# A change to a kernel

A Trainium2 kernel in raw Bass. Each change is traced through the code before it is run; then its result is given, and at the end why.

## The inputs

From the reference program:

~~~python
kernel_name = 'mk_perceiver_d2_seqx_r8_5f9300'
~~~

The reference program's inputs, by name, type and shape:

~~~text
x: float32 [2, 128, 256]
ctx_2048: float32 [2, 2048, 256]
L0_xattn_Wq: float32 [256, 256]
L0_xattn_Wk: float32 [256, 256]
L0_xattn_Wv: float32 [256, 256]
L0_attn_w_q: float32 [256, 2048]
L0_attn_b_q: float32 [2048]
L0_attn_w_k: float32 [256, 2048]
L0_attn_b_k: float32 [2048]
L0_attn_w_v: float32 [256, 2048]
L0_attn_b_v: float32 [2048]
L0_attn_w_o: float32 [2048, 256]
L0_attn_b_o: float32 [256]
L0_ffn_w1: float32 [682, 256]
L0_ffn_w3: float32 [682, 256]
L0_ffn_w2: float32 [256, 682]
L1_xattn_decay: float32 []
L1_xattn_W_in: float32 [256, 256]
L1_xattn_b_in: float32 [256]
L1_xattn_W_out: float32 [256, 256]
L1_xattn_b_out: float32 [256]
L1_xattn_gamma: float32 [256]
L1_xattn_beta: float32 [256]
L1_attn_W_mem: float32 [256, 288]
L1_attn_conv_k: float32 [4, 1, 288]
L1_attn_W_q: float32 [256, 512]
L1_attn_theta: float32 [1, 1, 32, 8, 8]
L1_attn_decay_slopes: float32 [28]
L1_attn_anchor_slopes: float32 [4]
L1_attn_score_scale: float32 [32]
L1_attn_W_re: float32 [32, 8, 48]
L1_attn_W_im: float32 [32, 8, 48]
L1_attn_norm_scale: float32 [1, 1, 32, 8]
L1_attn_W_out: float32 [768, 256]
L1_ffn_gate_w: float32 [16, 256]
L1_ffn_expert_gate_up: float32 [16, 352, 256]
L1_ffn_expert_down: float32 [16, 256, 176]
L1_ffn_shared_gate_up: float32 [1408, 256]
L1_ffn_shared_down: float32 [256, 704]
L1_ffn_shared_gate_vec: float32 [1, 256]
~~~

## The kernel

This version passes the check below. Parts that the changes do not touch are left out, as marked.

~~~python
from contextlib import ExitStack
import math
import concourse.bass as bass
from concourse import mybir
F32 = mybir.dt.float32
F16 = mybir.dt.float16
F32R = mybir.dt.float32r
U32 = mybir.dt.uint32
ALU = mybir.AluOpType
ACT = mybir.ActivationFunctionType
AX_X = mybir.AxisListType.X
P = 128
B, L, D = 2, 128, 256
KT = D // P
M = 2048
MB = M // P
NB = B * MB
XH, XD = 32, 8
GROUPS = XH // 4
SUBS = 4
ACC_BANKS = (7, 5)
CTX_SLOTS = V_SLOTS = P_SLOTS = 4
VP = 34
# ... lines 24 to 32 left out
SHARED = 4
UNITS = E + SHARED
ORDER = tuple(range(E, UNITS)) + tuple(range(E))
DT = 28
# ... lines 37 to 42 stand in the diff
        sems = {}
        def sem(name):
            if name not in sems:
                sems[name] = ctx.enter_context(nc.semaphore(name))
            return sems[name]
        def sb(name, shape, dt=F32):
            return ctx.enter_context(nc.sbuf_tensor("sb_" + name, shape, dt))
        ps = ctx.enter_context(nc.psum_tensor("ps", [P, 8, 512], F32))
        x = sb("x", [P, B, D])
        xn = sb("xn", [P, B, D])
# ... lines 53 to 57 left out
        id32 = sb("id32", [P, P])
        id16 = sb("id16", [P, P], F16)
# ... lines 60 to 63 left out
        w_xq = w_x[:, 0:KT * D].rearrange("p (k n) -> p k n", k=KT)
        w_xkv = w_x[:, KT * D:].rearrange("p (k n) -> p k n", k=KT)
# ... lines 66 to 80 left out
        decay = sb("decay", [P, 1])
# ... lines 82 to 90 left out
        geo = w_q4[:].rearrange("p k n -> p (k n)")
        accs = theta[:, 1024:2048].rearrange("p (b n) -> p b n", b=B)
        qraw = theta[:, 1024:1536].rearrange("p (b n) -> p b n", b=B)
        qpack = theta[:, 0:1024].bitcast(F16).rearrange("p (b n) -> p b n", b=B)
        qsq = theta[:, 1536:2048].rearrange("p (b n) -> p b n", b=B)
        qms = sb("qms", [P, B, XH])
        qrs = sb("qrs", [P, B, XH])
# ... lines 98 to 106 left out
        kraw = cut(o, 512).rearrange("p (s n) -> p s n", s=2); o += 512
# ... lines 108 to 110 left out
        kT = cut(o, 1024).bitcast(F16).rearrange("p (s g m) -> p s g m", s=2, g=GROUPS); o += 1024
        v_sb = cut(o, V_SLOTS * 16 * VP).rearrange("p (s h c) -> p s h c", s=V_SLOTS, h=16); o += V_SLOTS * 16 * VP
        probs = cut(o, 4096).rearrange("p (s a g n) -> p s a g n", s=4, a=2, g=4); o += 4096
        ksq = big[:, 12288:12800].rearrange("p (s n) -> p s n", s=2)
        kn = big[:, 12800:13056]
        kpack = big[:, 13056:14080].bitcast(F16).rearrange("p (s n) -> p s n", s=2)
        qT_x = w_ri[:].rearrange("p c t n -> p (c t n)")[:, 0:1024].bitcast(F16).rearrange(
            "p (b g n) -> p b g n", b=B, g=GROUPS)
        zer = cut(o, 256).bitcast(F16); o += 256
        rden = cut(o, 64).rearrange("p (b h) -> p b h", b=B); o += 64
        below = big[:, 13824:13824 + FCHUNK // 2].bitcast(F16)
        w_abs = big[:, 12288:12288 + HT_FFN * D]
        fsc = sb("fsc", [P, 12])
        w_tern = [big[:, 12288 + w * 768:12288 + (w + 1) * 768].bitcast(F16) for w in range(2)] + [
            w_ffn[:, 0, 0:768].bitcast(F16)]
        assert o <= ARENA, o
        dec = sb("dec", [P, 4])
        gprod = sb("gprod", [P, KT, P])
# ... lines 129 to 135 stand in the diff
        pw = sb("pw", [P, B, 32])
        logw = sb("logw", [P, 6, 32])
        iden = sb("iden", [P, B, 32])
        qkv_loads = [("w_attn", w_qkv[:, n, k], io[f"w_{c}"][:, k]) for n, c in enumerate("qkv") for k in range(KT)]
        loads = qkv_loads + [
            ("w_attn", w_o[:, 0:8], io["w_o"][:, 0:8]), ("w_attn", w_o[:, 8:16], io["w_o"][:, 8:16]),
            ("w_attn", b_qkv[:], io["b_qkv"]), ("w_attn", b_o[:], io["b_o"]),
            ("w_attn", mask[:], io["mask"]),
            ("w_ffn", w_ffn[:, 0], io["w_ffn"][:, 0]), ("w_ffn", w_ffn[:, 1], io["w_ffn"][:, 1]),
            ("w_ffn", w_ffn[:, 2], io["w_ffn"][:, 2]),
            ("w_sum", w_in[:], io["w_in"]), ("w_sum", w_out1[:], io["w_out1"]),
            ("w_sum", b_in[:], io["b_in"]), ("w_sum", vecs[:], io["vecs"]),
            ("w_phase", w_mem[:], io["w_mem"]), ("w_phase", w_conv[:], io["w_conv"]),
            ("w_phase", w_nrm[:], io["w_nrm"]), ("w_phase", small[:, 0:3], io["small"]),
            ("w_phase", tri[:], io["tri"]),
            ("w_moe", w_rt[:], io["w_rt"]), ("w_moe", iota[:], io["iota"]),
# ... lines 152 to 154 left out
            loaded[name] = loaded.get(name, 0) + 16
        block = ctx.enter_context(nc.Block())
        LN_OF = {"xattn": 0, "attn": 1, "ffn": 2, "summary": 3, "summary2": 4, "phase": 5, "moe": 6}
        WARM = {0: 20, 1: 24, 2: 24, 5: 75, 6: 24}
# ... lines 159 to 167 stand in the diff
                sp.dma_start(ctxT[:, s], io["ctx"][s]).then_inc(sem(f"ctx_loaded{s}"), 16)
            rest = list(loads)
            for m in range(CTX_SLOTS, NB):
                sp.wait_ge(sem("ctx_weighted"), m - CTX_SLOTS + 1)
                sp.dma_start(ctxT[:, m % CTX_SLOTS], io["ctx"][m]).then_inc(sem(f"ctx_loaded{m % CTX_SLOTS}"), 16)
                if rest:
# ... lines 174 to 180 stand in the diff
            sp.dma_start(w_out2, io["w_out2"]).then_inc(sem("late_loaded"), 16)
            sp.wait_ge(sem("acc_transposed"), B)
            sp.dma_start(theta[:], io["theta"]).then_inc(sem("late_loaded"), 16)
            sp.wait_ge(sem("qk_projected"), AH)
            sp.wait_ge(sem("v_projected"), AH // 2)
            for k in range(KT):
                if k:
                    sp.wait_ge(sem("h_projected"), HT_FFN)
                sp.dma_start(w_gu[:, k], io["w_gu"][k]).then_inc(sem("gu_loaded"), 16)
            sp.wait_ge(sem("y_gated"), 3 * B)
            sp.wait_ge(sem("last_y_gated"), B)
            sp.dma_start(w_down, io["w_down"]).then_inc(sem("down_loaded"), 16)
            sp.wait_ge(sem("x_final"), B)
            sp.dma_start(io["out"].rearrange("b l d -> l b d"), x[:]).then_inc(sem("stored"), 16)
            sp.wait_ge(sem("stored"), 16)
# ... lines 196 to 208 left out
        xf_half = cut(2560, 512).bitcast(F16).rearrange("p (c k n) -> p c k n", c=2, k=KT)
# ... lines 210 to 242 left out
        def layer_norm(dve, k, add=None, src=x, normed=True, apart=False):
            def normalise(b):
                dve.wait_ge(sem("ln_rstd"), B * k + b + 1)
                nc.vector.tensor_scalar(xn[:, b], src[:, b], mv[:, b, 0:1], rstd[:, b:b + 1], ALU.subtract,
                                        ALU.mult).then_inc(sem("ln_normed"), 1)
# ... lines 248 to 258 left out
        def ln_copy(dve, n, bank):
            dve.wait_ge(sem("ln_transposed"), n + 1)
            nc.vector.tensor_copy(xnT[:, :, :, 3:], ps[:, bank].rearrange("p (k b l) -> p k b l", k=KT, b=B)
                                  ).then_inc(sem("xnT_ready"), 1)
        def split_x(dve, half, bank, name):
            t = ps[:, bank].rearrange("p (k n) -> p k n", k=KT)
            high = half[:, 0] if half.dtype == F16 else half[:, 0].bitcast(F32)
            nc.vector.tensor_copy(half[:, 0], t).then_inc(sem(name + "_high"), 1)
            dve.wait_ge(sem(name + "_high"), 1)
            nc.vector.tensor_tensor(half[:, 1], t, high, ALU.subtract).then_inc(sem(name + "_low"), 1)
        def ln_rstd(act, k, batch=None):
            for b in range(B) if batch is None else (batch,):
# ... lines 271 to 273 left out
                nc.scalar.activation(rstd[:, b:b + 1], lnv[:, b:b + 1], ACT.Exp, scale=-0.5).then_inc(sem("ln_rstd"), 1)
        def keep_warm(n, bank):
            o = ones[:].bitcast(F16)
            for _ in range(n):
                nc.tensor.matmul(ps[:, bank, 0:256], o[:, 0:P], o, start=True, stop=True)
        def ln_transpose(pe, k, bank):
# ... lines 280 to 284 left out
            for b in range(B):
                pe.wait_ge(sem("ln_normed"), B * (k - (k > LN_OF["summary2"])) + b + 1)
                for kt in range(KT):
                    i = nc.tensor.transpose(ps[:, bank, (kt * B + b) * P:(kt * B + b + 1) * P],
# ... lines 289 to 383 left out
        def head_high(act, i):
            if i >= 2:
                act.wait_ge(sem("qk_projected"), i - 1)
            for w in range(2):
                nc.scalar.copy(qk_half[:, i % 2, 0, w], head_weights(i)[:, w]).then_inc(sem("qk_high"), 1)
        def value_weights(g):
            return w_qkv[:, 2, :, g * 256:(g + 1) * 256]
        def values_high(act, g):
            if g:
                act.wait_ge(sem("v_projected"), g)
            nc.scalar.copy(wv_half[:, 0], value_weights(g)).then_inc(sem("wv_high"), 1)
        def pool_attention(pool):
            def head_low(i):
                pool.wait_ge(sem("qk_high"), 2 * (i + 1))
                for w in range(2):
                    ins = nc.gpsimd.tensor_tensor(qk_half[:, i % 2, 1, w], head_weights(i)[:, w],
                                                  qk_half[:, i % 2, 0, w].bitcast(F32), ALU.subtract)
                ins.then_inc(sem("qk_low"), 1)
            def values_low(g):
                pool.wait_ge(sem("wv_high"), g + 1)
                nc.gpsimd.tensor_tensor(wv_half[:, 1], value_weights(g), wv_half[:, 0].bitcast(F32), ALU.subtract
# ... lines 405 to 412 left out
        def scalar_attention(act):
            act.wait_ge(sem("w_attn"), loaded["w_attn"])
            act.wait_ge(sem("kv_projected"), NB)
# ... lines 416 to 423 left out
            nc.scalar.activation(logw[:, 1], logw[:, 0], ACT.Exp, scale=-1.0).then_inc(sem("slope_step"), 1)
# ... lines 425 to 431 left out
            def take_values(g):
# ... lines 433 to 435 left out
                nc.scalar.copy(v_at[:, g % 4].rearrange("p b n -> p (b n)"), ps[:, 2]).then_inc(sem("v_copied"), 1)
            for i in range(AH + 2):
# ... lines 438 to 440 left out
                if 0 <= h < AH:
# ... lines 442 to 444 left out
                    for b in range(B):
                        nc.scalar.activation(p_at[:, h % 2, b], s_at[:, h % 2, b], ACT.Exp,
# ... lines 447 to 449 left out
                if 0 <= h < AH:
# ... lines 451 to 453 left out
                    nc.scalar.copy(pT_at[:, h % 2], ps[:, 4, 0:256].rearrange("p (b n) -> p b n", b=B)
# ... lines 455 to 459 left out
        def vector_attention(dve, add_previous):
# ... lines 461 to 466 left out
            def ternary(w, s):
# ... lines 468 to 471 left out
                V.scalar_tensor_tensor(w_tern[w][:, n], w_ffn[:, w, n], fsc[:, w + 6:w + 7], below, ALU.is_gt,
                                       ALU.subtract).then_inc(sem("ffn_ternary"), 1)
            for i in range(AH + 3):
                h = i - 2
                if 0 <= h < AH:
                    dve.wait_ge(sem("p_exp"), 2 * (h + 1))
                    step(dve, V.reciprocal(st_at[:, h % 2, 2], st_at[:, h % 2, 1]))
                    V.tensor_tensor(p_at[:, h % 2], p_at[:, h % 2],
                                    st_at[:, h % 2, 2, :, None].to_broadcast([P, B, L]), ALU.mult
                                    ).then_inc(sem("p_normed"), 1)
                if i < AH:
# ... lines 483 to 485 left out
                    V.tensor_scalar(qT[:, i % 2], ps[:, i % 2, 0:256], b_qkv[:, 0, i:i + 1], AD ** -0.5, ALU.add,
                                    ALU.mult).then_inc(sem("qk_taken"), 1)
# ... lines 488 to 490 left out
                if 0 <= h < AH:
# ... lines 492 to 494 left out
                    V.tensor_tensor(s_at[:, h % 2], ps[:, 3, 0:256].rearrange("p (b n) -> p b n", b=B),
                                    mask[:, None, :].to_broadcast([P, B, L]), ALU.add).then_inc(sem("s_masked"), 1)
                    dve.wait_ge(sem("s_masked"), h + 1)
                    V.tensor_reduce(st_at[:, h % 2, 0], s_at[:, h % 2], AX_X, ALU.max, negate=True
                                    ).then_inc(sem("s_negmax"), 1)
                h = i - 3
                if 0 <= h < AH:
                    dve.wait_ge(sem("o_summed"), h + 1)
                    V.tensor_scalar(oT_at[:, h], ps[:, 5, 0:256], b_qkv[:, 2, h:h + 1], None, ALU.add
# ... lines 504 to 510 stand in the diff
                    dve.wait_ge(sem("state_summed"), 1)
                    V.tensor_copy(state[:, 0:11], ps[:, 6, 0:11]).then_inc(sem("state_read"), 1)
                    dve.wait_ge(sem("state_read"), 1)
                    V.tensor_scalar(fsc[:, 3:6], state[:, 8:11], 1.0 / (HID * D), None, ALU.mult).then_inc(sem("ffn_scaled"), 1)
                    step(dve, V.tensor_scalar(bg[:], b_in[:], gsum[:, 0:1], None, ALU.mult))
                    dve.wait_ge(sem("ffn_scaled"), 1)
                    step(dve, V.tensor_scalar(fsc[:, 6:9], fsc[:, 3:6], 0.5, None, ALU.mult))
                    step(dve, V.tensor_scalar(fsc[:, 9:12], fsc[:, 3:6], -0.5, None, ALU.mult))
                    for et in range(KT):
                        step(dve, V.tensor_scalar(smean[:, et], state[:, et * B:et * B + B], bg[:, et:et + 1], 1.0 / M,
                                                  ALU.add, ALU.mult))
                    V.tensor_copy(smb, smean[:, :, :, None].to_broadcast([P, KT, B, P])).then_inc(sem("state_taken"), 1)
                if 6 <= i < 18:
                    ternary(*divmod(i - 6, 4))
                if i == AH // 2:
# ... lines 526 to 528 left out
                    step(dve, V.tensor_tensor(logw[:, 5], logw[:, 4], small[:, 2], ALU.mult))
                    for b in range(B):
                        step(dve, V.tensor_tensor(x[:, b], x[:, b], b_o[:], ALU.add))
                if i == AH + 1:
                    dve.wait_ge(sem("summary_ready"), 1)
                    step(dve, V.tensor_tensor(sumo, ps[:, 2].rearrange("p (b n) -> p b n", b=B),
                                              vecs[:, 0:1, :].to_broadcast([P, B, D]), ALU.add))
# ... lines 536 to 564 left out
        def scalar_ffn(act):
# ... lines 566 to 569 left out
            nc.scalar.copy(w2_tern, w_tern[2]).then_inc(sem("w2_ready"), 1)
            for j in range(HT_FFN + 1):
                if j < HT_FFN:
# ... lines 573 to 575 left out
                    nc.scalar.activation(silu_f[:, j % 2], ps[:, 1 + j % 4, 0:256], ACT.Silu, scale=fsc[:, 3:4]
                                         ).then_inc(sem("h_gated"), 1)
                t = j - 1
                if t >= 0:
# ... lines 580 to 582 left out
                    nc.scalar.copy(g_half[:, t % 4, 0], gT[:, t]).then_inc(sem("g_high"), 1)
        def vector_ffn(dve, add_previous):
# ... lines 585 to 588 left out
            for j in range(HT_FFN + 1):
                if j < HT_FFN:
                    dve.wait_ge(sem("h_gated"), j + 1)
                    V.scalar_tensor_tensor(gT[:, j], ps[:, 1 + j % 4, 256:512], fsc[:, 4:5], silu_f[:, j % 2], ALU.mult,
                                           ALU.mult).then_inc(sem("g_ready"), 1)
                t = j - 1
                if t >= 0:
                    dve.wait_ge(sem("g_high"), t + 1)
                    V.tensor_tensor(g_half[:, t % 4, 1], gT[:, t], g_half[:, t % 4, 0].bitcast(F32), ALU.subtract
                                    ).then_inc(sem("g_split"), 1)
            dve.wait_ge(sem("g_used"), HT_FFN)
            def add(b):
                step(dve, V.scalar_tensor_tensor(x[:, b], ps[:, 5 + b, 0:D], fsc[:, 5:6], x[:, b], ALU.mult, ALU.add))
            return add
        def vector_summary(dve, add_previous):
            V = nc.vector
            layer_norm(dve, LN_OF["summary"], add_previous)
            def add_summary(b):
                dve.wait_ge(sem("ln_normed"), B * LN_OF["summary"] + b + 1)
                step(dve, V.tensor_tensor(xn[:, b], xn[:, b], sumo[:, b], ALU.add))
            layer_norm(dve, LN_OF["summary2"], add_summary, xn, normed=False)
            def add(b):
                step(dve, V.scalar_tensor_tensor(xn[:, b], xn[:, b], mv[:, b, 0:1], vecs[:, 1], ALU.subtract, ALU.mult))
                dve.wait_ge(sem("ln_rstd"), B * LN_OF["summary2"] + b + 1)
                dve.wait_ge(sem("beta_added"), b + 1)
                step(dve, V.scalar_tensor_tensor(x[:, b], xn[:, b], rstd[:, b:b + 1], x[:, b], ALU.mult, ALU.add))
# ... lines 615 to 700 left out
        def vector_phase(dve, add_previous):
# ... lines 702 to 713 left out
            def fraction(kq):
                s = kq % 2
                V.tensor_tensor(frac[:, s], turns[:, s], frac[:, s], ALU.subtract).then_inc(sem("frac_ready"), 1)
# ... lines 717 to 735 left out
            V.tensor_tensor(pw[:], pw[:], logw[:, 5:6, :].to_broadcast([P, B, 32]), ALU.add).then_inc(sem("logp_ready"), 1)
# ... lines 737 to 751 left out
            for j in range(FT):
# ... lines 753 to 758 left out
                for c in range(2):
                    V.tensor_tensor(pa[:, j % 3, c], ps[:, 1 + j % 2].rearrange("p (c n) -> p c n", c=2),
                                    qf[kq][:, 2 * c:2 * c + 2], ALU.mult).then_inc(sem("state_used"), 1)
# ... lines 762 to 778 left out
            for b in range(B):
                V.tensor_tensor(yv[:, b, 576:768].rearrange("p (k n) -> p k n", n=24), ysc[:, 1, b, :, 0:24], ysg[1][:, b],
                                ALU.mult).then_inc(sem("last_y_gated"), 1)
# ... lines 782 to 787 left out
        def scalar_phase(act):
            ln_rstd(act, LN_OF["phase"])
            act.wait_ge(sem("logp_ready"), 1)
            nc.scalar.activation(pw[:], pw[:], ACT.Exp).then_inc(sem("pw_ready"), 1)
            def waves(kq):
# ... lines 793 to 799 left out
                nc.scalar.activation(cs[:, s, 1], frac[:, s], ACT.Sin, scale=TWO_PI).then_inc(sem("sin_ready"), 1)
# ... lines 801 to 810 left out
            def take_queries(kq):
                act.wait_ge(sem("q4_projected"), kq + 1)
                nc.scalar.copy(qf[kq][:, 0:2], ps[:, 3 + kq].rearrange("p (c n) -> p c n", c=2)).then_inc(sem("q4_taken"), 1)
                nc.scalar.activation(qf[kq][:, 2], ps[:, 3 + kq, 256:512], ACT.Copy, scale=-1.0).then_inc(sem("q4_taken"), 1)
                nc.scalar.copy(qf[kq][:, 3], ps[:, 3 + kq, 0:256]).then_inc(sem("q4_taken"), 1)
# ... lines 816 to 827 left out
        def pool_phase(pool):
            G = nc.gpsimd
# ... lines 830 to 836 left out
            def gate_y(kq):
                pool.wait_ge(sem("y_silu"), kq + 1)
                for b in range(B):
                    G.tensor_tensor(yv[:, b, kq * 192:kq * 192 + 192].rearrange("p (k n) -> p k n", n=24),
                                    ysc[:, kq % 2, b, :, 0:24], ysg[kq % 2][:, b], ALU.mult).then_inc(sem("y_gated"), 1)
# ... lines 842 to 929 left out
        def unit_high(act, u):
            if u >= 2:
                act.wait_ge(sem("gu_projected"), B * (u - 1))
            nc.scalar.copy(gu_half[:, u % 2, 0], unit_weights(u)).then_inc(sem("gu_high"), 1)
        def pool_experts(pool):
            for u in range(UNITS):
                pool.wait_ge(sem("gu_high"), u + 1)
                nc.gpsimd.tensor_tensor(gu_half[:, u % 2, 1], unit_weights(u),
                                        gu_half[:, u % 2, 0].bitcast(F32), ALU.subtract).then_inc(sem("gu_low"), 1)
        def scalar_experts(act):
# ... lines 940 to 944 left out
            nc.scalar.activation(ex[:, :, 16:17], lg[:, :, 16:17], ACT.Exp, scale=-1.0).then_inc(sem("shared_exp"), 1)
            act.wait_ge(sem("lg_shifted"), 1)
            nc.scalar.activation(ex[:, :, 0:16], ex[:, :, 0:16], ACT.Exp).then_inc(sem("routes_exp"), 1)
# ... lines 948 to 964 left out
        def take_H(act, n):
# ... lines 966 to 968 left out
            if PAIRS[n] + 2 < DT:
                nc.scalar.copy(HT[:, n % 4].rearrange("p t b n -> p (t b n)"), ps[:, 6 + n % 2]).then_inc(sem("HT_taken"), 1)
            else:
                w = UNITS * EI - (DT - 1) * P
                nc.scalar.copy(HT[:, n % 4, 0].rearrange("p b n -> p (b n)"), ps[:, 6 + n % 2, 0:256]
                               ).then_inc(sem("HT_last"), 1)
                nc.scalar.copy(HT[0:w, n % 4, 1].rearrange("p b n -> p (b n)"), ps[0:w, 6 + n % 2, 256:512]
                               ).then_inc(sem("HT_taken"), 1)
        def vector_experts(dve, add_previous):
            V = nc.vector
            layer_norm(dve, LN_OF["moe"], add_previous)
            ln_copy(dve, 4, 0)
# ... lines 981 to 984 left out
            step(dve, V.tensor_reduce(lmax, lg[:, :, 0:16], AX_X, ALU.max))
            V.tensor_tensor(ex[:, :, 0:16], lg[:, :, 0:16], lmax[:, :, None].to_broadcast([P, B, 16]), ALU.subtract
# ... lines 987 to 990 left out
            step(dve, V.tensor_copy(cw[:, :, E:UNITS], ex[:, :, 16:17].to_broadcast([P, B, SHARED])))
# ... lines 992 to 994 left out
            for k in range(B * UNITS):
                u, b = ORDER[k // B], k % B
                dve.wait_ge(sem("g_gated"), k + 1)
                V.scalar_tensor_tensor(H[:, b, u * EI:(u + 1) * EI], ps[:, 2 + k % 4, EI:2 * EI], cw[:, b, u:u + 1],
                                       esg[:, k % 4], ALU.mult, ALU.mult).then_inc(sem("h_ready"), 1)
# ... lines 1000 to 1004 left out
                if k == 2:
                    step(dve, V.tensor_copy(topf, topi))
                    step(dve, V.tensor_tensor(eq, iota[:, None, None, :].to_broadcast([P, B, TOPK, E]),
                                              topf[:, :, 0:TOPK, None].to_broadcast([P, B, TOPK, E]), ALU.is_equal))
                if k == 3:
                    step(dve, V.tensor_reduce(msk, eq.rearrange("p b k n -> p b n k"), AX_X, ALU.add))
                    step(dve, V.tensor_tensor(msk, msk, ex[:, :, 0:16], ALU.mult))
                if k == 4:
                    step(dve, V.tensor_reduce(cws, msk, AX_X, ALU.add))
                    step(dve, V.reciprocal(cws, cws))
                if k == 5:
                    step(dve, V.tensor_tensor(cw[:, :, 0:E], msk, cws[:, :, None].to_broadcast([P, B, E]), ALU.mult))
# ... lines 1017 to 1029 left out
        def pool_rest(pool):
            G = nc.gpsimd
# ... lines 1032 to 1034 left out
            for c in range(2):
                G.tensor_tensor(w_ri[:, c], w_ri[:, c], w_nrm[:, :, None].to_broadcast([P, FT, 96]), ALU.mult
# ... lines 1037 to 1039 left out
            for kt in range(KT):
                for w in range(CONV):
                    G.tensor_tensor(w_cm[:, kt, w], w_mem[:, kt], w_conv[:, w], ALU.mult).then_inc(sem("w_cm_ready"), 1)
            for b in range(B):
                pool.wait_ge(sem("ln_normed"), B * LN_OF["summary"] + b + 1)
                G.tensor_tensor(x[:, b], x[:, b], vecs[:, 2], ALU.add).then_inc(sem("beta_added"), 1)
# ... lines 1046 to 1048 left out
        def _(dve):
            V = nc.vector
            V.memset(ones[:], 1.0).then_inc(sem("ones_set"), 1)
            V.memset(zer, 0.0).then_inc(sem("zeros_set"), 1)
            V.memset(xnT[:, :, :, 0:3], 0.0)
            V.memset(v_sb, 0.0).then_inc(sem("v_cleared"), 1)
# ... lines 1055 to 1063 stand in the diff
                step(dve, V.reciprocal(dec[:, 2:3], dec[:, 1:2]))
            def decay_weights(t):
                first = geo[:, t * P - 1:t * P] if t else 0.0
                V.tensor_tensor_scan(geo[:, t * P:(t + 1) * P], dec[:, 2:3].to_broadcast([P, P]),
# ... lines 1068 to 1073 stand in the diff
                                ).then_inc(sem("q_meansq"), 1)
            def norm_q(b):
                dve.wait_ge(sem("q_rstd"), b + 1)
                step(dve, V.tensor_tensor(xn[:, b].rearrange("p (h d) -> p h d", d=XD),
                                          qraw[:, b].rearrange("p (h d) -> p h d", d=XD),
                                          qrs[:, b, :, None].to_broadcast([P, XH, XD]), ALU.mult))
            def pack_q(b):
                qn = xn[:, b]
                pack = qpack[:, b].rearrange("p (h s r d) -> p h s r d", s=2, r=2, d=XD)
                qn3 = qn.rearrange("p (h d) -> p h d", d=XD)
# ... lines 1084 to 1093 stand in the diff
            def take_v(t):
                if t >= V_SLOTS:
                    dve.wait_ge(sem("pv_done"), SUBS * (t - V_SLOTS + 1))
                for r in range(2):
                    i = V.tensor_copy(v_sb[:, t % V_SLOTS, :, 25 * r:25 * r + 8],
                                      ps[:, 7, 256 + 128 * r:384 + 128 * r].rearrange("p (h d) -> p h d", d=XD))
                i.then_inc(sem("kv_taken"), 1)
            def mean_squares(t):
                dve.wait_ge(sem("k_squared"), t + 1)
                V.tensor_reduce(kms[:, t % 2], ksq[:, t % 2].rearrange("p (h d) -> p h d", d=XD), AX_X, ALU.add
                                ).then_inc(sem("k_meansq"), 1)
            def pack_keys(t):
                dve.wait_ge(sem("k_rstd"), t + 1)
                knb = kn.rearrange("p (h d) -> p h d", d=XD)
                V.tensor_tensor(knb, kraw[:, t % 2].rearrange("p (h d) -> p h d", d=XD),
                                krs[:, t % 2, :, None].to_broadcast([P, XH, XD]), ALU.mult
# ... lines 1110 to 1113 left out
                pack = kpack[:, t % 2].rearrange("p (h s r d) -> p h s r d", s=2, r=2, d=XD)
                V.tensor_copy(pack[:, :, 0, 0], knb).then_inc(sem("k_high"), 1)
                dve.wait_ge(sem("k_high"), t + 1)
                V.tensor_tensor(pack[:, :, 0, 1], knb, pack[:, :, 0, 0], ALU.subtract).then_inc(sem("k_low"), 1)
# ... lines 1118 to 1120 left out
            def take_keys(t):
# ... lines 1122 to 1124 left out
                V.tensor_copy(kT[:, t % 2], ps[:, 7 if t else 5].bitcast(F16).rearrange("p (g m) -> p g m", g=GROUPS)
                              ).then_inc(sem("k_ready"), 1)
            def take_acc(b):
                dve.wait_ge(sem("pv_done"), SUBS * MB * (b + 1))
# ... lines 1129 to 1171 stand in the diff
                dve.wait_ge(sem("acc_transposed"), b + 1)
                t = ps[:, ACC_BANKS[b]].rearrange("p (j g r c) -> p j g r c", j=4, g=4, r=2)
                step(dve, V.reciprocal(rden[:, b].rearrange("p (h o) -> p h o", o=1),
                                       ps[:, ACC_BANKS[b]].rearrange("p (h c) -> p h c", c=16)[:, :, 8:9]))
                rd = rden[:, b].rearrange("p (j g r) -> p j g r", j=4, g=4)
                heads = xn[:, b].rearrange("p (r g j d) -> p r j g d", r=2, g=4, j=4)
                for r in range(2):
                    i = V.tensor_tensor(heads[:, r], t[:, :, :, r, 0:8],
                                        rd[:, :, :, r, None].to_broadcast([P, 4, 4, XD]), ALU.mult)
                i.then_inc(sem("heads_taken"), 1)
                dve.wait_ge(sem("heads_taken"), b + 1)
                step(dve, V.tensor_tensor(x[:, b], x[:, b], xn[:, b], ALU.add))
            vector_rest(dve, add_context)
        @block.gpsimd
        def _(pool):
            G = nc.gpsimd
            def square_keys(t):
                pool.wait_ge(sem("k_taken"), t + 1)
                G.tensor_tensor(ksq[:, t % 2], kraw[:, t % 2], kraw[:, t % 2], ALU.mult).then_inc(sem("k_squared"), 1)
            def split_context(t):
                pool.wait_ge(sem(f"ctx_loaded{t % CTX_SLOTS}"), 16 * (t // CTX_SLOTS + 1))
                if t >= 2:
                    pool.wait_ge(sem("kv_projected"), t - 1)
                G.tensor_copy(ctx_half[:, t % 2, 0], ctxT[:, t % CTX_SLOTS]).then_inc(sem("ctx_high"), 1)
                pool.wait_ge(sem("ctx_high"), t + 1)
                G.tensor_tensor(ctx_half[:, t % 2, 1], ctxT[:, t % CTX_SLOTS], ctx_half[:, t % 2, 0].bitcast(F32),
                                ALU.subtract).then_inc(sem("ctx_split"), 1)
            def weigh_context(t):
                pool.wait_ge(sem("geo_ready"), min(t + 1, MB))
                g = geo[:, None, (t % MB) * P:(t % MB + 1) * P].to_broadcast([P, KT, P])
                if t % MB == 0:
                    G.tensor_tensor(uacc[:, t // MB], ctxT[:, t % CTX_SLOTS], g, ALU.mult).then_inc(sem("ctx_weighted"), 1)
                    return
                pool.wait_ge(sem("ctx_weighted"), t)
# ... lines 1206 to 1251 stand in the diff
                nc.scalar.copy(qraw[:, b], ps[:, 1 + b, 0:256]).then_inc(sem("q_copied"), 1)
            def q_rstd(b):
                act.wait_ge(sem("q_meansq"), b + 1)
                nc.scalar.activation(qrs[:, b], qms[:, b], ACT.Ln, bias=1e-6, scale=1.0 / XD).then_inc(sem("q_log"), 1)
                act.wait_ge(sem("q_log"), b + 1)
# ... lines 1257 to 1271 stand in the diff
                act.wait_ge(sem("k_log"), t + 1)
                nc.scalar.activation(krs[:, t % 2], kln, ACT.Exp, scale=-0.5).then_inc(sem("k_rstd"), 1)
            def exps(n):
                act.wait_ge(sem("scores_done"), n // 2 + 1)
                if n >= P_SLOTS:
                    act.wait_ge(sem("pv_done"), n - P_SLOTS + 1)
# ... lines 1278 to 1296 stand in the diff
            T = nc.tensor
            def project(t):
# ... lines 1299 to 1304 stand in the diff
                    if t == 0 and n != 1:
                        pe.wait_ge(sem(("wkv_high", None, "wkv_split")[n]), 1)
                    for kt in range(KT):
                        i = T.matmul(ps[:, 7], ctx_half[:, t % 2, c, kt], wkv_half[:, d, kt], start=(n + kt == 0),
                                     stop=(n == 2 and kt == KT - 1))
                i.then_inc(sem("kv_projected"), 1)
            def turn_keys(t):
# ... lines 1312 to 1319 stand in the diff
                        i = T.transpose(out[r:r + 32, g * P:(g + 1) * P], kpack[:, t % 2, g * P + r:g * P + r + 32], id16[:])
                i.then_inc(sem("k_transposed"), 1)
            def turn_queries(b, bank):
                for g in range(GROUPS):
                    i = T.transpose(ps[:, bank].bitcast(F16)[:, g * P:(g + 1) * P], qpack[:, b, g * P:(g + 1) * P], id16[:])
                i.then_inc(sem("q_transposed"), 1)
            def scores(p):
                t, half = p // 2, p % 2
                pe.wait_ge(sem("k_ready"), t + 1)
                if p:
                    pe.wait_ge(sem("exp_done"), 2 * p - 1)
                for gg in range(4):
                    for j in range(4):
                        rows, n = slice(32 * j, 32 * j + 32), 2 * p + j // 2
                        i = T.matmul(ps[:, 2 * (n % 3) + j % 2, gg * P:(gg + 1) * P], kT[rows, t % 2, 4 * half + gg],
                                     qT_x[rows, t // MB, 4 * half + gg], start=True, stop=True)
                i.then_inc(sem("scores_done"), 1)
            def values(n):
                t, half = n // SUBS, n % SUBS // 2
                pe.wait_ge(sem("exp_done"), n + 1)
                head = slice(0, 9) if half == 0 else slice(9, VP)
                m = head.stop - head.start
                for a in range(2):
                    j = 2 * (n % 2) + a
                    for gg in range(4):
                        i = T.matmul(ps[32 * gg:32 * gg + m, 6, j * P:(j + 1) * P], v_sb[:, t % V_SLOTS, 4 * gg + j, head],
                                     probs[:, n % P_SLOTS, a, gg], start=False, stop=False, skip_group_check=True)
                i.then_inc(sem("pv_done"), 1)
            def turn_acc(b):
                for j in range(4):
                    if j % 2 == 0:
                        pe.wait_ge(sem("acc_taken"), 2 * b + j // 2 + 1)
                    i = T.transpose(ps[:, ACC_BANKS[b], j * P:(j + 1) * P], accs[:, b, j * P:(j + 1) * P], id32[:])
                i.then_inc(sem("acc_transposed"), 1)
            def open_acc():
# ... lines 1355 to 1361 stand in the diff
            pe.wait_ge(sem("wq_loaded"), 16)
            for b in range(B):
                for kt in range(KT):
                    i = T.matmul(ps[:, 1 + b, 0:256], xnT[:, kt, b, 3:], w_xq[:, kt], start=(kt == 0), stop=(kt == KT - 1))
# ... lines 1366 to 1375 left out
            turn_queries(0, 4)
            keep_warm(4, 0)
            turn_keys(0)
            pe.wait_ge(sem("q_ready"), 1)
            pe.wait_ge(sem("q_copied"), 2)
            for t in range(NB):
                scores(2 * t)
                if t == 0:
                    project(2)
                    scores(1)
                    values(0)
                    turn_keys(1)
                    project(3)
# ... lines 1389 to 1398 stand in the diff
                    turn_acc(0)
                scores(2 * t + 1)
                values(SUBS * t - 1)
                if t == MB:
                    project(t + 3)
# ... lines 1404 to 1411 stand in the diff
            turn_acc(1)
            tensor_rest(pe)
def layout(inputs):
    import numpy as np
# ... lines 1416 to 1424 left out
    c = f["ctx_2048"][:, ::-1].reshape(B, MB, P, KT, P)
    A["ctx"] = c.transpose(0, 1, 4, 3, 2).reshape(NB, P, KT, P)
    A["w_xq"] = tiles(f["L0_xattn_Wq"].T)
    kv = np.concatenate([f["L0_xattn_Wk"], f["L0_xattn_Wv"]])
    A["w_xkv"] = tiles(np.concatenate([kv[0::2], kv[1::2]]).T)
# ... lines 1430 to 1437 left out
    A["decay"] = rows(f["L1_xattn_decay"].reshape(1))
# ... lines 1439 to 1465 left out
    A["id32"] = np.eye(P, dtype=np.float32)
# ... lines 1467 to 1471 left out
def kernel(**inputs):
# ... lines 1473 to 1475 left out
    io, arrays = {}, {}
    for name, a in layout(inputs).items():
        arrays[f"in_{name}"] = a
        io[name] = nc.dram_tensor(f"in_{name}", a.shape, mybir.dt.from_np(a.dtype), kind="ExternalInput").ap()
    io["out"] = nc.dram_tensor("out", (B, L, D), F32, kind="ExternalOutput").ap()
    build_program(nc, io)
    return run_bass_kernel_spmd(nc, [arrays], core_ids=[0]).results[0]["out"]
~~~

## The check

Each version is built for the chip and then run in the instruction-level simulator with its race detector on. The run must end, and the outputs must be finite and agree with the reference within bounds. A version can fail by a data race, a semaphore race, a deadlock, NaN or inf, wrong values, a read of memory that it has not written, or a refusal by the build. The simulator fills memory that was never written with NaN and refuses most reads of bytes that still belong to an earlier tile.

## Change 1, to the kernel above

~~~diff
--- before.py
+++ after.py
@@ -37,6 +37,8 @@
 TWO_PI = 2.0 * math.pi
 ARENA = 9792
 ROUND_MAGIC = 1.5 * 2.0 ** 23
+ACT_VALUES = (1, 2, 3, 4)
+TURN_AT = 13
 def build_program(nc, io):
     ctx = ExitStack()
     with ctx:
@@ -129,7 +131,7 @@
         uacc = sb("uacc", [P, B, KT, P])
         usum = sb("usum", [P, KT, B])
         gsum = sb("gsum", [P, 1])
-        gsums = sb("gsums", [P, 4])
+        gsums = sb("gsums", [P, MB])
         state = sb("state", [P, 16])
         smean = sb("smean", [P, KT, B])
         bg = sb("bg", [P, KT])
@@ -159,9 +161,10 @@
         @block.sync
         def _(sp):
             sp.dma_start(x[:], io["x"].rearrange("b l d -> l b d")).then_inc(sem("x_loaded"), 16)
-            sp.dma_start(id32[:], io["id32"]).then_inc(sem("x_loaded"), 16)
+            sp.dma_start(id32[:], io["id32"]).then_inc(sem("id32_loaded"), 16)
+            sp.dma_start(w_xkv, io["w_xkv"]).then_inc(sem("wkv_loaded"), 16)
+            sp.dma_start(w_xq, io["w_xq"]).then_inc(sem("wq_loaded"), 16)
             sp.dma_start(ctxT[:, 0], io["ctx"][0]).then_inc(sem("ctx_loaded0"), 16)
-            sp.dma_start(decay[:], io["decay"]).then_inc(sem("decay_loaded"), 16)
             sp.dma_start(ctxT[:, 1], io["ctx"][1]).then_inc(sem("ctx_loaded1"), 16)
             sp.dma_start(id16[:], io["id16"]).then_inc(sem("id16_loaded"), 16)
             for s in range(2, CTX_SLOTS):
@@ -174,7 +177,7 @@
                     name, dst, src = rest.pop(0)
                     sp.dma_start(dst, src).then_inc(sem(name), 16)
             sp.wait_ge(sem("ctx_weighted"), NB)
-            sp.wait_ge(sem("geo_summed"), 4)
+            sp.wait_ge(sem("geo_summed"), MB)
             sp.dma_start(w_q4[:], io["w_q4"]).then_inc(sem("late_loaded"), 16)
             sp.wait_ge(sem("scores_done"), 2 * NB)
             sp.dma_start(w_ri[:], io["w_ri"]).then_inc(sem("w_ri_loaded"), 16)
@@ -504,7 +507,7 @@
                                     ).then_inc(sem("o_taken"), 1)
                 if i == 1:
                     dve.wait_ge(sem("ctx_weighted"), NB)
-                    dve.wait_ge(sem("geo_summed"), 4)
+                    dve.wait_ge(sem("geo_summed"), MB)
                     V.tensor_reduce(gsum[:], gsums[:], AX_X, ALU.add).then_inc(sem("u_ready"), 1)
                     V.tensor_reduce(usum[:].rearrange("p k b -> p b k"), uacc[:], AX_X, ALU.add).then_inc(sem("u_ready"), 1)
                 if i == 3:
@@ -1055,9 +1058,8 @@
             dve.wait_ge(sem("v_cleared"), 1)
             V.memset(v_sb[:, :, :, 8:9], 1.0)
             V.memset(v_sb[:, :, :, 33:34], 1.0)
-            dve.wait_ge(sem("x_loaded"), 32)
+            dve.wait_ge(sem("x_loaded"), 16)
             layer_norm(dve, LN_OF["xattn"])
-            ln_copy(dve, 0, 0)
             def decay_rate():
                 dve.wait_ge(sem("decay_exp"), 1)
                 step(dve, V.tensor_scalar(dec[:, 1:2], dec[:, 0:1], 1.0, None, ALU.add))
@@ -1068,6 +1070,8 @@
                                      ones[:, 0:1].to_broadcast([P, P]), first, ALU.mult, ALU.add
                                      ).then_inc(sem("geo_ready"), 1)
                 dve.wait_ge(sem("geo_ready"), t + 1)
+            def sum_weights(n):
+                V.tensor_reduce(gsums[:, n:n + 1], geo[:, n * P:(n + 1) * P], AX_X, ALU.add).then_inc(sem("geo_summed"), 1)
             def mean_squares_q(b):
                 dve.wait_ge(sem("q_squared"), b + 1)
                 V.tensor_reduce(qms[:, b], qsq[:, b].rearrange("p (h d) -> p h d", d=XD), AX_X, ALU.add
@@ -1084,10 +1088,6 @@
                 step(dve, V.tensor_copy(pack[:, :, 0, 0], qn3))
                 step(dve, V.tensor_tensor(pack[:, :, 1, 0], qn3, pack[:, :, 0, 0], ALU.subtract))
                 V.tensor_copy(pack[:, :, :, 1], pack[:, :, :, 0]).then_inc(sem("q_packed"), 1)
-            def take_q(b):
-                dve.wait_ge(sem("q_transposed"), b + 1)
-                V.tensor_copy(qT_x[:, b], ps[:, 7].bitcast(F16).rearrange("p (g n) -> p g n", g=GROUPS)
-                              ).then_inc(sem("q_ready"), 1)
             def take_k(t):
                 dve.wait_ge(sem("kv_projected"), t + 1)
                 V.tensor_copy(kraw[:, t % 2], ps[:, 7, 0:256]).then_inc(sem("k_taken"), 1)
@@ -1129,43 +1129,38 @@
                 for c in range(2):
                     V.tensor_copy(accs[:, b, c * 256:(c + 1) * 256], ps[:, 6, c * 256:(c + 1) * 256]
                                   ).then_inc(sem("acc_taken"), 1)
+            decay_rate()
+            ln_copy(dve, 0, 0)
             dve.wait_ge(sem("wkv_high"), 1)
             V.tensor_tensor(wkv_half[:, 1], w_xkv, wkv_half[:, 0].bitcast(F32), ALU.subtract).then_inc(sem("wkv_split"), 1)
-            decay_rate()
+            decay_weights(0)
+            decay_weights(1)
             mean_squares_q(0)
-            decay_weights(0)
-            take_k(0)
             norm_q(0)
             mean_squares(0)
+            dve.wait_ge(sem("k_taken"), 1)
+            take_v(0)
             pack_q(0)
             pack_keys(0)
-            take_k(1)
+            mean_squares(1)
             take_keys(0)
-            take_v(1)
-            mean_squares(1)
-            decay_weights(1)
             pack_keys(1)
             for t in range(NB):
                 if t + 2 < NB:
                     take_k(t + 2)
-                    take_v(t + 2)
+                    if t + 2 not in ACT_VALUES:
+                        take_v(t + 2)
                     if t + 2 < MB:
                         decay_weights(t + 2)
+                    else:
+                        sum_weights(t + 2 - MB)
                     mean_squares(t + 2)
-                if t == 6:
-                    take_q(1)
                 if t + 1 < NB:
                     take_keys(t + 1)
-                if t == MB:
-                    take_acc(0)
                 if t + 2 < NB:
                     pack_keys(t + 2)
-                if t == 1:
+                if t == 4:
                     mean_squares_q(1)
-                if MB <= t < MB + 4:
-                    n = t - MB
-                    V.tensor_reduce(gsums[:, n:n + 1], geo[:, n * 512:(n + 1) * 512], AX_X, ALU.add
-                                    ).then_inc(sem("geo_summed"), 1)
             def add_context(b):
                 if b == 1:
                     take_acc(1)
@@ -1206,46 +1201,46 @@
                 G.tensor_tensor(gprod[:], ctxT[:, t % CTX_SLOTS], g, ALU.mult).then_inc(sem("ctx_weighed"), 1)
                 pool.wait_ge(sem("ctx_weighed"), t - t // MB)
                 G.tensor_tensor(uacc[:, t // MB], uacc[:, t // MB], gprod[:], ALU.add).then_inc(sem("ctx_weighted"), 1)
-            def pack_q1():
-                b = 1
+            qn1 = xn[:, 1].rearrange("p (h d) -> p h d", d=XD)
+            pack1 = qpack[:, 1].rearrange("p (h s r d) -> p h s r d", s=2, r=2, d=XD)
+            def norm_q1():
                 pool.wait_ge(sem("q_rstd"), 2)
-                qn = xn[:, b]
-                G.tensor_tensor(qn.rearrange("p (h d) -> p h d", d=XD), qraw[:, b].rearrange("p (h d) -> p h d", d=XD),
-                                qrs[:, b, :, None].to_broadcast([P, XH, XD]), ALU.mult).then_inc(sem("q1_normed"), 1)
+                pool.wait_ge(sem("q_copied"), 2)
+                G.tensor_tensor(qn1, qraw[:, 1].rearrange("p (h d) -> p h d", d=XD),
+                                qrs[:, 1, :, None].to_broadcast([P, XH, XD]), ALU.mult).then_inc(sem("q1_normed"), 1)
+            def high_q1(r):
                 pool.wait_ge(sem("q1_normed"), 1)
-                pack = qpack[:, b].rearrange("p (h s r d) -> p h s r d", s=2, r=2, d=XD)
-                qn1 = qn.rearrange("p (h d) -> p h d", d=XD)
-                for r in range(2):
-                    G.tensor_copy(pack[:, :, 0, r], qn1).then_inc(sem("q1_high"), 1)
-                pool.wait_ge(sem("q1_high"), 2)
-                for r in range(2):
-                    i = G.tensor_tensor(pack[:, :, 1, r], qn1, pack[:, :, 0, r], ALU.subtract)
-                i.then_inc(sem("q1_packed"), 1)
+                G.tensor_copy(pack1[:, :, 0, r], qn1).then_inc(sem("q1_high"), 1)
+            def low_q1(r):
+                pool.wait_ge(sem("q1_high"), r + 1)
+                G.tensor_tensor(pack1[:, :, 1, r], qn1, pack1[:, :, 0, r], ALU.subtract).then_inc(sem("q1_packed"), 1)
             split_context(0)
             split_context(1)
+            weigh_context(0)
             split_context(2)
-            square_keys(1)
+            weigh_context(1)
             split_context(3)
-            weigh_context(0)
-            weigh_context(1)
             for t in range(2, NB):
                 square_keys(t)
                 if t + 2 < NB:
                     split_context(t + 2)
                 weigh_context(t)
-                if t == 4:
-                    pack_q1()
+                if t == TURN_AT - 6:
+                    norm_q1()
+                if TURN_AT - 5 <= t < TURN_AT - 3:
+                    high_q1(t - TURN_AT + 5)
+                if TURN_AT - 3 <= t < TURN_AT - 1:
+                    low_q1(t - TURN_AT + 3)
             pool_rest(pool)
         @block.scalar
         def _(act):
             nc.scalar.preload_act_table_set("natural_log_exp_and_others")
-            act.dma_start(w_xkv, io["w_xkv"]).then_inc(sem("wkv_loaded"), 16)
-            act.dma_start(w_xq, io["w_xq"]).then_inc(sem("wq_loaded"), 16)
+            act.dma_start(decay[:], io["decay"]).then_inc(sem("decay_loaded"), 16)
             ln_rstd(act, LN_OF["xattn"])
+            act.wait_ge(sem("decay_loaded"), 16)
+            nc.scalar.activation(dec[:, 0:1], decay[:], ACT.Exp, scale=-1.0).then_inc(sem("decay_exp"), 1)
             act.wait_ge(sem("wkv_loaded"), 16)
             nc.scalar.copy(wkv_half[:, 0], w_xkv).then_inc(sem("wkv_high"), 1)
-            act.wait_ge(sem("decay_loaded"), 16)
-            nc.scalar.activation(dec[:, 0:1], decay[:], ACT.Exp, scale=-1.0).then_inc(sem("decay_exp"), 1)
             def take_queries(b):
                 act.wait_ge(sem("q_projected"), b + 1)
                 nc.scalar.activation(qsq[:, b], ps[:, 1 + b, 0:256], ACT.Square).then_inc(sem("q_squared"), 1)
@@ -1257,15 +1252,21 @@
                 if b == 0:
                     act.wait_ge(sem("q_copied"), 1)
                 nc.scalar.activation(qrs[:, b], qrs[:, b], ACT.Exp, scale=-0.5).then_inc(sem("q_rstd"), 1)
+            def first_keys(t):
+                act.wait_ge(sem("kv_projected"), t + 1)
+                nc.scalar.activation(ksq[:, t], ps[:, 7, 0:256], ACT.Square).then_inc(sem("k_squared"), 1)
+                nc.scalar.copy(kraw[:, t], ps[:, 7, 0:256]).then_inc(sem("k_taken"), 1)
+            def first_values(t):
+                if t >= V_SLOTS:
+                    act.wait_ge(sem("pv_done"), SUBS * (t - V_SLOTS + 1))
+                act.wait_ge(sem("k_taken"), t + 1)
+                for r in range(2):
+                    i = nc.scalar.copy(v_sb[:, t % V_SLOTS, :, 25 * r:25 * r + 8],
+                                       ps[:, 7, 256 + 128 * r:384 + 128 * r].rearrange("p (h d) -> p h d", d=XD))
+                i.then_inc(sem("kv_taken"), 1)
             take_queries(0)
             q_rstd(0)
-            act.wait_ge(sem("k_taken"), 1)
-            nc.scalar.activation(ksq[:, 0], kraw[:, 0], ACT.Square).then_inc(sem("k_squared"), 1)
-            act.wait_ge(sem("v_cleared"), 1)
-            for r in range(2):
-                i = nc.scalar.copy(v_sb[:, 0, :, 25 * r:25 * r + 8],
-                                   ps[:, 7, 256 + 128 * r:384 + 128 * r].rearrange("p (h d) -> p h d", d=XD))
-            i.then_inc(sem("kv_taken"), 1)
+            first_keys(0)
             def key_rstd(t):
                 act.wait_ge(sem("k_meansq"), t + 1)
                 nc.scalar.activation(kln, kms[:, t % 2], ACT.Ln, bias=1e-6, scale=1.0 / XD).then_inc(sem("k_log"), 1)
@@ -1278,19 +1279,31 @@
                 bank = 2 * (n % 3)
                 nc.scalar.activation(probs[:, n % P_SLOTS].rearrange("p a g n -> p a (g n)"), ps[:, bank:bank + 2],
                                      ACT.Exp, scale=XD ** -0.5).then_inc(sem("exp_done"), 1)
+            def turned_queries(b, bank):
+                act.wait_ge(sem("q_transposed"), b + 1)
+                nc.scalar.copy(qT_x[:, b], ps[:, bank].bitcast(F16).rearrange("p (g n) -> p g n", g=GROUPS)
+                               ).then_inc(sem("q_ready"), 1)
             key_rstd(0)
             take_queries(1)
-            act.wait_ge(sem("q_transposed"), 1)
-            nc.scalar.copy(qT_x[:, 0], ps[:, 4].bitcast(F16).rearrange("p (g n) -> p g n", g=GROUPS)
-                           ).then_inc(sem("q_ready"), 1)
+            first_keys(1)
+            act.wait_ge(sem("v_cleared"), 1)
+            first_values(1)
             key_rstd(1)
+            turned_queries(0, 4)
             for t in range(NB):
                 for c in range(SUBS):
                     exps(SUBS * t + c)
+                    if c == 0 and t + 2 in ACT_VALUES:
+                        first_values(t + 2)
                     if c == 1 and t + 2 < NB:
                         key_rstd(t + 2)
-                    if t == 2 and c == 0:
+                    if t == 6 and c == 0:
                         q_rstd(1)
+                    if t == TURN_AT and c == 2:
+                        turned_queries(1, 2 * ((SUBS * t + 1) % 3))
+                    if t == MB and c == 0:
+                        act.wait_ge(sem("pv_done"), SUBS * MB)
+                        nc.scalar.copy(accs[:, 0], ps[:, 6]).then_inc(sem("acc_taken"), 2)
             scalar_rest(act)
         @block.tensor
         def _(pe):
@@ -1299,6 +1312,7 @@
                 pe.wait_ge(sem("ctx_split"), t + 1)
                 if t >= 1:
                     pe.wait_ge(sem("kv_taken"), t)
+                    pe.wait_ge(sem("k_taken"), t)
                 if t >= 3:
                     pe.wait_ge(sem("k_ready"), t - 1)
                 for n, (c, d) in enumerate(HALF_PRODUCTS):
@@ -1312,8 +1326,7 @@
                 pe.wait_ge(sem("k_packed"), t + 1)
                 if t >= 1:
                     pe.wait_ge(sem("kv_taken"), min(t + 2, NB))
-                if t == 7:
-                    pe.wait_ge(sem("q_ready"), 2)
+                    pe.wait_ge(sem("k_taken"), min(t + 2, NB))
                 out = ps[:, 7 if t else 5].bitcast(F16)
                 for g in range(GROUPS):
                     for r in range(0, P, 32):
@@ -1355,7 +1368,7 @@
                 T.matmul(ps[:, 6], zer[:, 0:128], zer, start=True, stop=False, skip_group_check=True)
             pe.wait_ge(sem("ones_set"), 1)
             keep_warm(WARM[LN_OF["xattn"]], 0)
-            pe.wait_ge(sem("x_loaded"), 32)
+            pe.wait_ge(sem("id32_loaded"), 16)
             ln_transpose(pe, LN_OF["xattn"], 0)
             keep_warm(6, 6)
             pe.wait_ge(sem("xnT_ready"), 1)
@@ -1389,10 +1402,6 @@
                     continue
                 values(SUBS * t - 3)
                 values(SUBS * t - 2)
-                if t == 6:
-                    pe.wait_ge(sem("q1_packed"), 1)
-                    pe.wait_ge(sem("kv_taken"), t + 3)
-                    turn_queries(1, 7)
                 if t + 1 < NB:
                     turn_keys(t + 1)
                 else:
@@ -1404,8 +1413,14 @@
                     pe.wait_ge(sem("acc_taken"), 2)
                     open_acc()
                 values(SUBS * t)
+                if t == TURN_AT:
+                    pe.wait_ge(sem("q1_packed"), 2)
+                    pe.wait_ge(sem("exp_done"), SUBS * t + 2)
+                    turn_queries(1, 2 * ((SUBS * t + 1) % 3))
                 if t != MB and t + 3 < NB:
                     project(t + 3)
+                if t == TURN_AT:
+                    pe.wait_ge(sem("q_ready"), 2)
             values(SUBS * NB - 3)
             values(SUBS * NB - 2)
             values(SUBS * NB - 1)
~~~

### Trace

1. Hunks in order.
- Constants `ACT_VALUES = (1, 2, 3, 4)` and `TURN_AT = 13`. MB is 16 and NB is 32.
- `gsums` widens from 4 to 16 columns.
- Sync: `id32` gets its own semaphore `id32_loaded`; `w_xkv` and `w_xq` move to this queue; `decay` leaves it.
- `geo_summed` waits go from 4 to MB, in two places.
- Vector: `x_loaded` wait 16, `decay_rate()` before `ln_copy`, new `sum_weights`, `take_q` gone, `take_k(0)`, `take_k(1)` and the v copies of tiles 1 to 4 gone, `take_v(0)` added, `take_acc(0)` gone, `mean_squares_q(1)` at t == 4.
- Pool: `square_keys(1)` gone; batch 1 query packing split into pieces at t = 7 to 11.
- Scalar: decay load, `first_keys`, `first_values`, `turned_queries`, and the copy of bank 6 into `accs[:, 0]` with `acc_taken` +2.
- Tensor: extra `k_taken` waits; second `turn_queries` at t == 13 into bank `2 * (53 % 3)` = 4.

2. Loads. `x_loaded` now receives one +16, and the Vector wait asks 16. The Tensor engine waits `id32_loaded` 16 before `ln_transpose`. No printed line waits for 32. `decay_loaded` and `dec[:, 0:1]` precede `decay_exp`, which `decay_rate()` awaits. Could that block? Scalar reaches it after `ln_rstd`, which needs only the Vector `layer_norm` issued earlier, so no cycle.

3. `geo_summed`. `sum_weights(t + 2 - MB)` runs for t = 14..29, n = 0..15: sixteen increments, and columns 0..15 of `gsums` are all written. `geo` block 15 comes from `decay_weights(15)` at t = 13, whose `geo_ready` wait is on the same engine, before n = 0 is summed. `w_q4` overwrites `geo` only after `geo_summed` 16 and `ctx_weighted` 32. Clean.

4. `k_taken` and `kv_taken` now have two incrementing engines. Can counts be met by the wrong one? `project(t)` waits `kv_taken` t and `k_taken` t, and tile t's takes wait `kv_projected` t+1. So each tile's two increments come after all of the previous tile's. `kv_taken`: tile 0 Vector, 1 to 4 Scalar, 5 on Vector, all chained through `project`. `k_squared`: tiles 0 and 1 Scalar, and `square_keys(2)` on Pool waits `k_taken` 3, which follows `project(2)`, which follows `k_taken` 2. The Square is issued before that copy on the FIFO Scalar queue. Ordered.

5. Bank 7. Do two engines read it together? The PSUM page of the Trainium skill says that even two reads of one bank and quadrant collide. Tile 0: Scalar reads twice, then +1 `k_taken`; Vector has `dve.wait_ge(sem("k_taken"), 1)` before `take_v(0)`. Tile 1: Scalar alone. Tiles 2 to 4: Vector `take_k`, then `first_values` waits `k_taken` t+1. Tensor writers `project` and `turn_keys` wait for both counts (turn_keys: `min(t + 2, NB)`). `take_keys(t+1)` reads after `turn_keys(t+1)`, hence after `kv_taken` t+3; the next `project(t+3)` waits `k_ready` t+2. No overlap.

6. SBUF of these tiles. `kraw[:, 1]` is written by Scalar and read by Vector in `pack_keys(1)`, which waits `k_rstd` 2; `first_values(1)` had Scalar wait `k_taken` 2 before that `key_rstd(1)`. `ksq[:, 0]` is rewritten by `square_keys(2)` after `take_k(2)`, behind `mean_squares(0)` on Vector. `v_sb`: Scalar waits `v_cleared` 1 before its first write; columns 0:8 and 25:33 miss the ones at 8 and 33, and `take_v(0)` on Vector follows those memsets. Slot 0 at tile 4 waits `pv_done` 4.

7. Start-up progress. Scalar: queries 0, `q_rstd(0)`, `first_keys(0)`, `key_rstd(0)`, queries 1, `first_keys(1)` needing `project(1)`, which needs `take_v(0)`. Vector reaches it after `mean_squares_q(0)`, `norm_q(0)`, `mean_squares(0)`, all fed by Scalar work already issued. The first `project` calls are in left-out lines. Pool's `weigh_context(0)` before `split_context(2)` needs `geo_ready` 1, which depends only on decay and the `wkv_split` ahead of it. At t = 0 `first_values(2)` after `exps(0)` waits `k_taken` 3: `project(2)` follows `scores(0)` on Tensor. At t = 2 `first_values(4)` asks `pv_done` 4, and `exps(8)` already asked 5. It moves.

8. Batch 1 packing. Pool at t = 7 waits `q_rstd` 2, from Scalar at t = 6, c = 0, after `exps(24)`. That needs `scores(12)`, `k_ready` 7, and `key_rstd(7)` with `square_keys(7)`, which Pool issues before `norm_q1`. `key_rstd(8)`, needing `square_keys(8)`, is at c = 1, after the release. `q_meansq` 2 comes from Vector t = 4. `high_q1` gets r = 0, 1 at t = 8, 9 and `low_q1` gets 0, 1 at t = 10, 11; `q1_high` r+1 and `q1_packed` 2 agree.

9. Turn at t = 13. Tensor: `scores(26)` fills n = 52, 53; n = 53 sits in banks 4 and 5. `scores(27)` fills n = 54, 55 in banks 0..3. Then `exp_done` 54 means `exps(53)` is finished, so bank 4 is free. Scalar after `exps(54)` (needs `scores_done` 28, `pv_done` 51) waits `q_transposed` 2 and copies. Tensor waits `q_ready` 2 after `project(16)`, before `scores(28)`, whose n = 56 uses banks 4 and 5. `qT_x[:, 1]` is first read at t = 16. Both sides advance.

10. Bank 6 at t = 16. Scalar, after `exps(64)`, waits `pv_done` 64. Is that a cycle? `values(63)` follows `scores(33)`, which wants `exp_done` 65, met by `exps(64)`. `exps(64)` itself wants `pv_done` 61, met by `values(60)` at t = 15. Tensor then waits `acc_taken` 2 before `open_acc()`, so no write meets the read. `accs[:, 0]` covers `theta` 1024..1535, the bytes of `qraw`; the last reader, `norm_q1`, is ordered by `q1_packed`, `q_transposed`, then Scalar. `take_acc(1)` brings counts 3 and 4 after `pv_done` 128.

11. `then_inc(sem("acc_taken"), 2)` is a compute increment of 2. The Trainium skill's overview lists compute semaphores as incrementing by 1. Whether the builder refuses another value is shown by no printed line. Every waiter (1, 2, 3, 4) is satisfied consistently. This stays a residual doubt of kind H.

12. Weighing. No race, cycle, unwritten read or wrong count was found. The riskiest new access is the reuse of score bank 4 for the batch 1 queries, closed by `pe.wait_ge(sem("exp_done"), SUBS * t + 2)` and `pe.wait_ge(sem("q_ready"), 2)`. The increment of 2 and the left-out lines hold the remaining risk. The forecast is a pass.

Verdict before the run: it passes the check (chance of passing: 80 in 100).

### Result

The version passed the check. It also gave the right result on a Trainium2 chip.

## Why change 1 passed

A near version failed with a data race:

~~~text
PsumBankConflict: PSUM bank conflict (core 0): DVE READ(ps) and the earlier Activation READ(ps) both use PSUM bank 7, partitions 0-31, and nothing orders them: the earlier instruction is Activation instruction #13 and engine DVE is only synchronized with Activation instructions through #11.
Prior Instruction I-2172 : ACT TensorCopy out=[dt.float32@sb_arena_set+1024:[[9792, 128], [1, 256]]] in=[dt.float32@ps_set+3584:[[4096, 128], [1, 256]]]  update:S[k_taken]++1
Current Instruction I-200 : DVE TensorCopy wait:S[kv_projected]>=1 out=[dt.float32@sb_arena_set+2720:[[9792, 128], [34, 16], [1, 8]]] in=[dt.float32@ps_set+3840:[[4096, 128], [1, 128]]] 
~~~

From that version to this one:

~~~diff
--- before.py
+++ after.py
@@ -1138,7 +1138,7 @@
             mean_squares_q(0)
             norm_q(0)
-            dve.wait_ge(sem("kv_projected"), 1)
+            mean_squares(0)
+            dve.wait_ge(sem("k_taken"), 1)
             take_v(0)
-            mean_squares(0)
             pack_q(0)
             pack_keys(0)
@@ -1260,5 +1260,5 @@
                 if t >= V_SLOTS:
                     act.wait_ge(sem("pv_done"), SUBS * (t - V_SLOTS + 1))
-                act.wait_ge(sem("kv_projected"), t + 1)
+                act.wait_ge(sem("k_taken"), t + 1)
                 for r in range(2):
                     i = nc.scalar.copy(v_sb[:, t % V_SLOTS, :, 25 * r:25 * r + 8],
~~~

Bank 7 of `ps` is the easiest place to break. For tile 0 the change moves the key copies to Scalar (`first_keys(0)`: a Square, then a copy that increments `k_taken`) while Vector copies the values from the same bank in `take_v(0)`. The PSUM page of the Trainium skill states the rule: two engines on one bank and quadrant collide even when both read, whether or not the columns differ.

Here Vector has `dve.wait_ge(sem("k_taken"), 1)` before `take_v(0)`, so both Scalar reads are over. In the near version Vector waited only for `kv_projected` 1, which says that the matmul has written the bank, not that Scalar has left it. The message names that pair: a Scalar copy from `ps` offset 3584, updating `k_taken`, and a Vector copy from offset 3840 (256 further) in the 16 by 8 pattern of `take_v`, waiting for `kv_projected` 1.

`mean_squares(0)` alone would not close it, because `k_squared` comes from the Square and the copy is issued after it. The other differing line has the same role for tiles 2 to 4, where Vector's `take_k` and Scalar's `first_values` share bank 7; the message does not name those tiles.

The trace in hindsight. The forecast was right. Step 5 decided it: it cites the read-against-read rule and closes tile 0 by the `k_taken` wait, the line the near version lacked.

Step 7 is false in "depends only on decay and the `wkv_split` ahead of it": `ln_copy(dve, 0, 0)` also stands ahead on Vector and waits for `ln_transposed`, so the Tensor transposes, `id32_loaded` and `layer_norm` are in the chain too. No cycle follows, since that chain needs nothing from `split_context(2)`.

Step 7 rests on left-out lines for the first `project` calls. The result settles step 11: the build takes `then_inc(sem("acc_taken"), 2)`, and the run on the chip gave the right values.

To carry over. When a change moves one of two readers of a PSUM bank to another engine, check that the second reader waits for the first reader's last read of that bank, not merely for the matmul that filled it.
